# A change to a kernel

A Trainium2 kernel in raw Bass. Each change is traced through the code before it is run; then its result is given, and at the end why.

## The inputs

From the reference program:

~~~python
kernel_name = 'mk_conv_preact_d4_conv_nhwc256_r4_b1da8f'
~~~

The reference program's inputs, by name, type and shape:

~~~text
x: float32 [2, 64, 64, 64]
L0_conv_gcn_weight: float32 [256, 256]
L0_conv_gcn_bias: float32 [256]
L0_conv_gcn_qw: float32 [64, 256]
L0_conv_gcn_qb: float32 [64]
L0_conv_gcn_kw: float32 [64, 256]
L0_conv_gcn_kb: float32 [64]
L0_conv_gcn_vw: float32 [256, 256]
L0_conv_gcn_vb: float32 [256]
L0_conv_qw: float32 [64, 256]
L0_conv_qb: float32 [64]
L0_conv_kw: float32 [64, 256]
L0_conv_kb: float32 [64]
L0_conv_vw: float32 [256, 256]
L0_conv_vb: float32 [256]
L1_conv_W_in: float32 [256, 64]
L1_conv_W_conv: float32 [128, 1, 4]
L1_conv_b_conv: float32 [128]
L1_conv_W_xproj: float32 [36, 128]
L1_conv_W_dt: float32 [128, 4]
L1_conv_b_dt: float32 [128]
L1_conv_A_log: float32 [128, 16]
L1_conv_D_param: float32 [128]
L1_conv_W_out: float32 [64, 128]
L1_conv_gamma: float32 [64]
L1_conv_beta: float32 [64]
L2_conv_t_norm_w: float32 [2, 64]
L2_conv_t_Win: float32 [2, 64, 296]
L2_conv_t_Wconv: float32 [2, 160, 4]
L2_conv_t_bconv: float32 [2, 160]
L2_conv_t_dt_bias: float32 [2, 8]
L2_conv_t_A_log: float32 [2, 8]
L2_conv_t_D: float32 [2, 8]
L2_conv_t_gn_w: float32 [2, 128]
L2_conv_t_Wout: float32 [2, 128, 64]
L2_conv_b_norm_w: float32 [2, 64]
L2_conv_b_Win: float32 [2, 64, 296]
L2_conv_b_Wconv: float32 [2, 160, 4]
L2_conv_b_bconv: float32 [2, 160]
L2_conv_b_dt_bias: float32 [2, 8]
L2_conv_b_A_log: float32 [2, 8]
L2_conv_b_D: float32 [2, 8]
L2_conv_b_gn_w: float32 [2, 128]
L2_conv_b_Wout: float32 [2, 128, 64]
L3_conv_t_norm_w: float32 [2, 64]
L3_conv_t_Win: float32 [2, 64, 296]
L3_conv_t_Wconv: float32 [2, 160, 4]
L3_conv_t_bconv: float32 [2, 160]
L3_conv_t_dt_bias: float32 [2, 8]
L3_conv_t_A_log: float32 [2, 8]
L3_conv_t_D: float32 [2, 8]
L3_conv_t_gn_w: float32 [2, 128]
L3_conv_t_Wout: float32 [2, 128, 64]
L3_conv_b_norm_w: float32 [2, 64]
L3_conv_b_Win: float32 [2, 64, 296]
L3_conv_b_Wconv: float32 [2, 160, 4]
L3_conv_b_bconv: float32 [2, 160]
L3_conv_b_dt_bias: float32 [2, 8]
L3_conv_b_A_log: float32 [2, 8]
L3_conv_b_D: float32 [2, 8]
L3_conv_b_gn_w: float32 [2, 128]
L3_conv_b_Wout: float32 [2, 128, 64]
~~~

## The kernel

This version passes the check below. Parts that the changes do not touch are left out, as marked.

~~~python
from contextlib import ExitStack
import concourse.bass as bass
from concourse import mybir
F32 = mybir.dt.float32
BF16 = mybir.dt.bfloat16
ALU = mybir.AluOpType
ACT = mybir.ActivationFunctionType
AX = mybir.AxisListType
NB, L, CH = 2, 64, 64
P = NB * CH
TOK = L * L
BANK = 512
# ... lines 13 to 15 left out
PADL = L + 3
# ... lines 17 to 35 left out
    return sum(n for _, n in cols)
# ... lines 37 to 42 left out
def program(nc, x, consts, pool_sel, state_sel, l0w, l1w, callw, out):
    ctx = ExitStack()
    with ctx:
        sems = {}
        def sb(name, cols):
            return ctx.enter_context(nc.sbuf_tensor(name, [128, cols], F32))[:, :]
        def sg(name):
            if name not in sems:
                sems[name] = ctx.enter_context(nc.semaphore(name))
            return sems[name]
        class Order:
            def __init__(self, eng, name, base=0):
                self.eng, self.name, self.base, self.n = eng, name, base, 0
            def __call__(self, ins):
                self.n += 1
                ins.then_inc(sg(self.name), 1)
                self.eng.wait_ge(sg(self.name), self.base + self.n)
        bank = [ctx.enter_context(nc.psum_tensor(f"bank{i}", [128, BANK], F32))[:, :] for i in range(8)]
        X = sb("X", TOK)
        Y = sb("Y", TOK)
        XP = sb("XP", 1 + L * PADL + 7)
        XN = XP[:, 0:TOK]
        Z2 = sb("Z2", 2 * TOK)
        O = sb("O", TOK)
        SS = sb("SS", TOK)
# ... lines 68 to 76 stand in the diff
            a, b = Cs[name]
            return cst[0:parts, a:b]
        ident = C("ident")
        XN3, O3, Y3 = (t.rearrange("p (i j) -> p i j", j=L) for t in (XN, O, Y))
        Z24 = Z2.rearrange("p (h i j) -> p h i j", h=2, j=L)
# ... lines 82 to 85 left out
            return t3[:, 8 * g:8 * g + 8, :]
        def grid(t):
# ... lines 88 to 94 stand in the diff
        SEQS = 8 * PADL
        X2 = [work[:, 1024 * i:1024 * i + 1024] for i in range(2)]
        XS = [[work[:, 2048 + SEQS * (2 * i + b):2048 + SEQS * (2 * i + b + 1)] for b in range(2)] for i in range(2)]
        BB = work[:, 4192:5216]
# ... lines 99 to 106 stand in the diff
        DK = [SQ[:, 3072:3584], SQ[:, 3584:4096], O[:, 3072:3584]]
# ... lines 108 to 130 stand in the diff
        selBC = Z2[:, 6144:8192].bitcast(BF16)
        parts = [work[:, a:a + 256].bitcast(BF16) for a in (2560, 5632)]
        dt1, u1, z1 = ([SQ[:, a:a + 512], work[:, b:b + 512]] for a, b in ((3584, 3584), (2048, 4096), (2560, 4608)))
        rest = work[:, 3072:3584]
        hs = [Z2[:, 512 * i:512 * i + 512] for i in range(4)]
        c_copy = [Z2[:, 2048 + 512 * i:2560 + 512 * i] for i in range(4)]
# ... lines 137 to 149 left out
        def rounds(eng, mod_pre, call, mod_post):
# ... lines 151 to 155 left out
                mod_post(m)
        def every(tau, period, offset, count):
# ... lines 158 to 163 stand in the diff
                front(s, 0)
            for t in range(-2, NK1 * S1 + 5):
# ... lines 166 to 171 left out
        def _(sp):
            sp.dma_start(cst, consts).then_inc(sg("constants_loaded"), 16)
            for b in range(NB):
                sp.dma_start(Otok[:, :, b, :], x_tok[b].rearrange("(t p) c -> p t c", p=128)).then_inc(
                    sg("x_loaded"), 16)
            sp.dma_start(w0, l0w).then_inc(sg("stage0_weights_loaded"), 16)
            sp.dma_start(poolS, pool_sel).then_inc(sg("stage0_weights_loaded"), 16)
            sp.dma_start(w1, l1w).then_inc(sg("stage1_weights_loaded"), 16)
            sp.dma_start(stateS, state_sel).then_inc(sg("stage1_weights_loaded"), 16)
            for d in range(2):
                sp.dma_start(raws[d], callw[d]).then_inc(sg(f"block_weights_loaded{d}"), 16)
            def call(m, n, d, c):
                def rows_of_x(g):
                    sp.wait_ge(sg("normed"), c * 8 + g + 1)
                    if g >= 2:
                        sp.wait_ge(sg("x_projected"), c * 16 + 2 * (g - 1))
                        sp.wait_ge(sg("bc_projected"), c * 8 + g - 1)
                    a = SEQS * g
                    for b in range(NB):
                        own, dst = XP[64 * b:64 * b + 64, :], XS[g % 2][b]
                        sp.dma_start(dst[0:64, :], own[:, a + 1:a + 1 + SEQS]).then_inc(sg(f"x_rows{g % 2}"), 16)
                        sp.dma_start(dst[64:128, :], own[:, a:a + SEQS]).then_inc(sg(f"x_rows{g % 2}"), 16)
                def rows_of_decay(g):
# ... lines 195 to 224 stand in the diff
                    rows_of_x(g)
                    rows_of_decay(g)
                if c + 2 < 8:
                    sp.wait_ge(sg(f"block_done{d}"), m * 2 + n + 1)
                    sp.dma_start(raws[d], callw[c + 2]).then_inc(sg(f"block_weights_loaded{d}"), 16)
            rounds(sp, lambda m: None, call, lambda m: None)
            for b in range(NB):
                sp.wait_ge(sg("out_turned"), 8)
                sp.dma_start(out_tok[b].rearrange("(t p) c -> p t c", p=128), Otok[:, :, b, :]).then_inc(
                    sg("output_stored"), 16)
            sp.wait_ge(sg("output_stored"), 32)
# ... lines 236 to 240 left out
        def _(pe):
            mm, tr = nc.tensor.matmul, nc.tensor.transpose
            def groupnorm(g):
                pe.wait_ge(sg("gn_sum"), g + 1)
                mm(bank[7][:, 0:1], C("pair"), small[:, 0:1], start=True, stop=True).then_inc(sg("gn_mean"), 1)
                pe.wait_ge(sg("gn_square"), g + 1)
                mm(bank[7][:, 8:9], C("pair"), small[:, 2:3], start=True, stop=True).then_inc(sg("gn_var"), 1)
# ... lines 248 to 332 left out
            def stage1():
# ... lines 334 to 356 left out
                def slot(t):
                    k, s = t // S1, t % S1
                    tb, ta = t + 2, t - 3
                    if tb < NK1 * S1:
# ... lines 361 to 367 left out
                        mm(bank[4 + tb % 2], selBC[0:96, one:one + 128], part, start=True, stop=True).then_inc(
# ... lines 369 to 371 left out
                        mm(bank[6], selBC[0:96, 2048 + one:2176 + one], part, start=True, stop=True).then_inc(
# ... lines 373 to 396 left out
            def call(m, n, d, c):
                raw = raws[d]
                def W(name):
                    a, b = Ws[name]
                    return raw[:, a:b]
                for g in range(NGROUP):
                    pe.wait_ge(sg(f"squared{g % 2}"), c * 4 + g // 2 + 1)
                    j = 32 * (g % 4)
                    last = mm(bank[g // 4][j:j + 32, :], C("mean2"), SQ[:, BANK * g:BANK * g + BANK], start=True,
# ... lines 406 to 408 left out
                for g in range(NGROUP):
                    pe.wait_ge(sg("norm_scale"), c * 2 + g // 4 + 1)
                    if g == 6:
                        pe.wait_ge(sg("norm_log"), c * 2 + 2)
                    j = 32 * (g % 4)
# ... lines 414 to 426 stand in the diff
                        last = mm(bank[2][32 * g:32 * g + 32, :], W("wdt")[:, 16 - 16 * x_:48 - 16 * x_],
# ... lines 428 to 437 stand in the diff
                        if k >= 1:
                            pe.wait_ge(sg("x_ready"), c * 16 + k)
                        mm(bank[3], ones_b[0:32, :], bias_x[0:32, :], start=True, stop=False, skip_group_check=True)
                    for j in (2 * half, 2 * half + 1):
                        q = (4 * k + j) % 8
                        for at, w in ((3, wxa), (1, wxb)):
                            for b in range(NB):
                                last = mm(bank[3][64 * b:64 * b + 64, 128 * j:128 * j + 128],
                                          XS[(k // 2) % 2][b][:, PADL * q + at:PADL * q + at + L], w, start=False,
                                          stop=(at == 1), tile_position=(0, 64 * b), skip_group_check=True)
                    if half == 1:
                        last.then_inc(sg("x_projected"), 1)
                def project_bc(g):
                    pe.wait_ge(sg(f"x_rows{g % 2}"), (c * 4 + g // 2 + 1) * 64)
                    if g >= 1:
                        pe.wait_ge(sg("gm_ready"), c * 8 + g)
                    for t, at in ((0, 3), (1, 1)):
                        for j in range(4):
                            src = XS[g % 2][j % 2].rearrange("p (q l) -> p q l", l=PADL)[:, :, at:at + L]
                            last = mm(bank[6][32 * j:32 * j + 32, :], wbc[t][:, 32 * j:32 * j + 32], src,
                                      start=(t == 0), stop=(t == 1), tile_position=(0, 32 * j),
                                      skip_group_check=True)
                    last.then_inc(sg("bc_projected"), 1)
                def scores(g):
                    pe.wait_ge(sg("bc_ready"), c * 8 + g + 1)
# ... lines 463 to 466 left out
                def decay_logs(u):
# ... lines 468 to 470 left out
                    rows = LHS[r][:, 2 * a:2 * a + 128]
                    if u % 8 == 0:
                        pe.wait_ge(sg(f"decay_cols{r}"), (c * 4 + u // 16 + 1) * 96)
                        pe.wait_ge(sg(f"decay_rows{r}"), (c * 4 + u // 16 + 1) * 192)
                    if u >= 1:
                        pe.wait_ge(sg("d2_copied"), c * L + u)
                    mm(bank[2], rows[32:64, :], cols[32:64, :, :], start=True, stop=True,
# ... lines 478 to 480 left out
                    mm(bank[u % 2], rows[0:32, :], cols[0:32, :, :], start=True, stop=True,
                       tile_position=(0, 0)).then_inc(sg("decay_logs1"), 1)
                def y(u):
# ... lines 484 to 490 stand in the diff
                    xs = X2[k % 2][:, 256 * j:256 * j + 256]
                    for hd in range(2):
                        for by, first_ in ((Dhalf, True), (MM[u % 2], False)):
                            for h4 in range(4):
                                h = 4 * hd + h4
                                a = 256 * hd + 64 * j
                                last = mm(bank[4 + k % 2][32 * h4:32 * h4 + 32, a:a + 64],
# ... lines 498 to 501 left out
                def sum_squares(g):
# ... lines 503 to 510 stand in the diff
                    for hd in range(2):
# ... lines 512 to 531 stand in the diff
            stage0()
# ... lines 533 to 537 left out
        def _(act):
            A = nc.scalar.activation
            def groupnorm(g):
                act.wait_ge(sg("gn_centre"), g + 1)
                A(SQ, X, ACT.Square, bias=small[:, 1:2], accum_out=small[:, 2:3]).then_inc(sg("gn_square"), 1)
                act.wait_ge(sg("gn_var"), g + 1)
                A(small[:, 3:4], bank[7][:, 8:9], ACT.Ln, bias=C("eps5")).then_inc(sg("gn_log"), 1)
                act.wait_ge(sg("gn_log"), g + 1)
                A(small[:, 4:5], small[:, 3:4], ACT.Exp, scale=-0.5).then_inc(sg("gn_scale"), 1)
            def softplus_exp(prefix, v, e, r, base):
# ... lines 548 to 550 left out
                A(e, e, ACT.Exp, scale=-1.0).then_inc(sg(prefix + "_e"), 1)
                act.wait_ge(sg(prefix + "_e"), base + 1)
                A(r, e, ACT.Ln, bias=C("two")).then_inc(sg(prefix + "_log"), 1)
                act.wait_ge(sg(prefix + "_log"), base + 1)
                A(r, r, ACT.Exp, scale=-1.0).then_inc(sg(prefix + "_exp"), 1)
            act.wait_ge(sg("constants_loaded"), 16)
            for k in range(1, 8, 2):
                act.wait_ge(sg("in_turned"), k + 1)
                A(X[:, BANK * k:BANK * k + BANK], bank[k], ACT.Copy).then_inc(sg("x_placed"), 1)
            groupnorm(0)
            act.wait_ge(sg("stage0_dve"), DVE0.index("neg") + 1)
            A(SQ[0:16, 1344:1360], SQ[0:16, 1344:1360], ACT.Exp, bias=small[0:16, 9:10],
              accum_out=small[0:16, 10:11]).then_inc(sg("stage0_act"), 1)
            act.wait_ge(sg("stage0_dve"), DVE0.index("neg2") + 1)
            A(SQ[:, 1856:1872], SQ[:, 1856:1872], ACT.Exp, bias=small[:, 13:14],
              accum_out=small[:, 14:15]).then_inc(sg("stage0_act"), 1)
# ... lines 567 to 575 left out
            def stage(f, tp, b):
                cols = XN3[:, :, f * J1:f * J1 + J1].rearrange("p i j -> p j i")
                A(st[64 * tp:64 * tp + 64, J1 * b:J1 * b + J1, 3 + tp:3 + L],
                  cols[64 * b:64 * b + 64, :, 0:L - tp], ACT.Copy).then_inc(sg("s1_staged"), 1)
            def front(s, f):
                par = f % 2
                if s == 1:
                    act.wait_ge(sg("s1_front_x"), f + 1)
                    A(t, bank[0], ACT.Tanh, bias=hb, scale=0.5).then_inc(sg("s1_tanh_x"), 1)
                if s == 2:
                    act.wait_ge(sg("s1_tanh_x"), f + 1)
                    A(bank[0], bank[0], ACT.Identity, bias=hb, scale=0.5).then_inc(sg("s1_half_x"), 1)
# ... lines 588 to 609 left out
                if s == 11:
                    act.wait_ge(sg("s1dt_e"), f + 1)
                    A(w1_, w0_, ACT.Ln, bias=C("two")).then_inc(sg("s1dt_log"), 1)
                    act.wait_ge(sg("s1dt_log"), f + 1)
                    A(bank[0], w1_, ACT.Exp, scale=-1.0).then_inc(sg("s1dt_exp"), 1)
# ... lines 615 to 617 left out
            def slot(t_):
                k, s = t_ // S1, t_ % S1
                te = t_ + 2
                if te < NK1 * S1:
# ... lines 622 to 624 left out
                    A(c_copy[te % 4], bank[6], ACT.Copy).then_inc(sg("s1_c_copied"), 1)
# ... lines 626 to 629 left out
                    A(dA[te % 2][:, :, 1:L], dt1[(te // S1) % 2].rearrange("p (s l) -> p s l", l=L)[:, :, 1:L],
                      ACT.Exp, scale=negA[:, te % S1:te % S1 + 1]).then_inc(sg("s1_dA"), 1)
                if next_front(t_) is not None:
                    front(s, next_front(t_))
                if k >= 1 and s == 4:
                    act.wait_ge(sg("s1_out"), k)
                    A(O3[:, :, (k - 1) * J1:k * J1].rearrange("p i j -> p j i"),
                      bank[1][:, 0:256].rearrange("p (j i) -> p j i", i=L), ACT.Copy).then_inc(sg("s1_stored"), 1)
# ... lines 638 to 641 left out
            for ch, at in enumerate(chunks):
                act.wait_ge(sg("ln_centred"), ch + 1)
                A(SQ[:, at], O[:, at], ACT.Square).then_inc(sg("ln_square"), 1)
            for ch, at in enumerate(chunks):
                act.wait_ge(sg("ln_var"), ch + 1)
                A(SS[:, at], bank[ch], ACT.Ln, bias=C("eps5")).then_inc(sg("ln_log"), 1)
                act.wait_ge(sg("ln_log"), ch + 1)
                A(SS[:, at], SS[:, at], ACT.Exp, scale=-0.5).then_inc(sg("ln_scale"), 1)
            def call(m, n, d, c):
                raw = raws[d]
                def W(name):
                    a, b = Ws[name]
                    return raw[:, a:b]
                nc.scalar.preload_act_table_set(LN_EXP)
                act.wait_ge(sg(f"block_weights_loaded{d}"), (m * 2 + n) * 16 + 16)
                A(expA, W("alog"), ACT.Exp).then_inc(sg("expA_ready"), 1)
                act.wait_ge(sg("y_ready"), y_value(m, n, d))
                for g in range(0, NGROUP, 2):
                    A(grid(SQ[:, BANK * g:BANK * g + BANK]), group_of(Y3, d, g), ACT.Square).then_inc(
                        sg("squared0"), 1)
                for half in range(2):
                    act.wait_ge(sg("norm_ms"), c * 2 + half + 1)
                    A(scale2[half], bank[half], ACT.Ln, bias=C("eps6")).then_inc(sg("norm_log"), 1)
# ... lines 665 to 686 stand in the diff
                        act.wait_ge(sg("decay_logs2"), c * L + u + 1)
                        if u >= 2:
                            act.wait_ge(sg("decay_least"), c * L + u - 1)
                        A(D2C[u % 2], bank[2], ACT.Copy).then_inc(sg("d2_copied"), 1)
                    u = tau + 1
# ... lines 692 to 713 stand in the diff
                        if g >= 1:
                            act.wait_ge(sg("squares_psum"), c * 8 + g)
                        for hd in range(2):
                            last = A(squares[hd], Z2[:, TOK * hd + BANK * g:TOK * hd + BANK * g + BANK], ACT.Square)
                        last.then_inc(sg("gated_squared"), 1)
                    g = every(tau, 8, 13, NGROUP)
                    if g is not None:
                        act.wait_ge(sg("squares_psum"), c * 8 + g + 1)
                        A(gate, bank[7], ACT.Ln, bias=C("eps6x4")).then_inc(sg("gate_log"), 1)
                        act.wait_ge(sg("gate_log"), c * 8 + g + 1)
                        A(gate, gate, ACT.Exp, scale=-0.5).then_inc(sg("gate_scale"), 1)
            rounds(act, lambda m: groupnorm(m + 2), call, lambda m: None)
            for k in range(1, 8, 2):
                act.wait_ge(sg("out_in_psum"), k + 1)
                A(O[:, BANK * k:BANK * k + BANK], bank[k], ACT.Copy).then_inc(sg("out_turned"), 1)
        @block.gpsimd
        def _(pool):
# ... lines 731 to 754 left out
            def call(m, n, d, c):
                order = Order(pool, "split_order_p", c * 3)
                hi, mid, lo = SPLIT["F"]
# ... lines 758 to 761 left out
                g.tensor_tensor(lo, rest_p, mid, ALU.subtract).then_inc(sg("split_F"), 1)
# ... lines 763 to 774 left out
        def _(dve):
# ... lines 776 to 849 left out
            D = SS[:, 1024:2048].rearrange("p (i h) -> p i h", h=16)
# ... lines 851 to 942 left out
            def scan(t_):
# ... lines 944 to 947 left out
                v.tensor_tensor_scan(hs[t_ % 4], bank[2 + t_ % 2], dbu[t_ % 2], 0.0, ALU.mult, ALU.add).then_inc(
                    sg("s1_h"), 1)
            def read_out(k):
# ... lines 951 to 953 left out
                v.scalar_tensor_tensor(bank[1], u1[k % 2], W1("dp"), bank[7], ALU.mult, ALU.add).then_inc(
# ... lines 955 to 974 left out
            chunks = [slice(BANK * ch, BANK * ch + BANK) for ch in range(NCHUNK)]
            for ch, at in enumerate(chunks):
                dve.wait_ge(sg("ln_mean"), ch + 1)
                v.tensor_tensor(O[:, at], O[:, at], bank[ch], ALU.subtract).then_inc(sg("ln_centred"), 1)
            dve.wait_ge(sg("ln_centred"), NCHUNK)
            order = Order(dve, "ln_order")
            for ch, at in enumerate(chunks):
                dve.wait_ge(sg("ln_scale"), ch + 1)
# ... lines 983 to 988 stand in the diff
                    a, b = Ws[name]
                    return raw[:, a:b]
                dve.wait_ge(sg("y_ready"), y_value(m, n, d))
                for g in range(1, NGROUP, 2):
                    yg = group_of(Y3, d, g)
# ... lines 994 to 1004 stand in the diff
                                           ALU.mult).then_inc(sg("normed"), 1)
# ... lines 1006 to 1027 stand in the diff
                    softplus(i, DT, dte, dtr, dty, order)
                v.tensor_scalar(dL, DT, 1e-36, 0.125, ALU.max, ALU.mult).then_inc(sg("dt_bounded"), 1)
                dve.wait_ge(sg("expA_ready"), c + 1)
# ... lines 1031 to 1074 stand in the diff
                        dve.wait_ge(sg("y_psum"), c * L + 4 * (k - 1))
                    for b in range(NB):
                        h = slice(64 * b, 64 * b + 64)
                        last = v.scalar_tensor_tensor(
                            X2[k % 2].rearrange("p (n b e) -> p n b e", b=2, e=HP)[h, :, b, :],
# ... lines 1080 to 1085 stand in the diff
                        dve.wait_ge(sg("scored"), c * 8 + g)
                    for b in range(NB):
                        h = slice(32 * b, 32 * b + 32)
                        v.scalar_tensor_tensor(
                            BB[h, :].rearrange("p (u b s) -> p u b s", b=2, s=L)[:, :, b, :], grid(TBC[h, :]), 1.0,
                            grid(bank[6][h, :]), ALU.add, ALU.mult)
                def gate_c(g):
                    v.scalar_tensor_tensor(C2[0:64, :], TBC[64:128, :], 1.0, bank[6][64:128, :], ALU.add,
                                           ALU.mult).then_inc(sg("bc_ready"), 1)
                def scale_scores(g):
                    dve.wait_ge(sg("scored"), c * 8 + g + 1)
                    if g >= 2:
                        dve.wait_ge(sg("mixed"), c * L + 8 * (g - 1))
                    v.tensor_tensor(grid(GM[g % 2]), grid(bank[6]), C("diag2").unsqueeze(1).broadcast_to([128, 8, L]),
# ... lines 1100 to 1105 stand in the diff
                def add_squares(g):
                    dve.wait_ge(sg("gated_squared"), c * 8 + g + 1)
                    v.tensor_tensor(squares[0], squares[0], squares[1], ALU.add).then_inc(sg("squares_added"), 1)
                def grow(g):
                    dve.wait_ge(sg("out_psum"), c * 8 + g + 1)
                    dve.wait_ge(sg("gate_scale"), c * 8 + g + 1)
                    v.tensor_tensor(grown, bank[7], gate, ALU.mult).then_inc(sg("scaled"), 1)
# ... lines 1113 to 1119 stand in the diff
                        dve.wait_ge(sg("d2_copied"), c * L + u + 1)
# ... lines 1121 to 1135 stand in the diff
                dve.wait_ge(sg("y_ready"), y_value(m, n, d) + 1)
                v.tensor_copy(small[:, 60:61], small[:, 60:61]).then_inc(sg(f"block_done{d}"), 1)
            def entry(m):
                groupnorm(m + 2, Y, "y_ready")
            def leave(m):
                v.tensor_tensor(X, X, Y, ALU.add).then_inc(sg("x_added"), 1)
                dve.wait_ge(sg("x_added"), m + 1)
            v.memset(small[:, 60:61], 0.0)
            rounds(dve, entry, call, leave)
            v.tensor_copy(small[:, 61:62], X[:, 0:1]).then_inc(sg("x_final"), 1)
            for k in range(0, 8, 2):
                dve.wait_ge(sg("out_in_psum"), k + 1)
                v.tensor_copy(O[:, BANK * k:BANK * k + BANK], bank[k]).then_inc(sg("out_turned"), 1)
def _constants():
# ... lines 1150 to 1183 left out
    lo = (5 * l) // 21
# ... lines 1185 to 1206 left out
def _pack(cols, given):
# ... lines 1208 to 1210 left out
    for name, a in given.items():
        lo, hi = at[name]
# ... lines 1213 to 1250 left out
def _block(norm_w, Win, Wconv, bconv, dt_bias, A_log, D, gn_w, Wout):
# ... lines 1252 to 1270 left out
    for hd in range(2):
        wz = np.zeros((2, 64, 4, 2, 16), np.float32)
        wo = np.zeros((4, 2, 16, 2, 64), np.float32)
# ... lines 1274 to 1281 left out
    g["alog"], g["dh"] = np.tile(A_log, 16), np.broadcast_to(D, (128, 8))
# ... lines 1283 to 1307 left out
~~~

## The check

Each version is built for the chip and then run in the instruction-level simulator with its race detector on. The run must end, and the outputs must be finite and agree with the reference within bounds. A version can fail by a data race, a semaphore race, a deadlock, NaN or inf, wrong values, a read of memory that it has not written, or a refusal by the build. The simulator fills memory that was never written with NaN and refuses most reads of bytes that still belong to an earlier tile.

## Change 1, to the kernel above

~~~diff
--- before.py
+++ after.py
@@ -68,9 +68,9 @@
         SQ = sb("SQ", TOK)
         cst = sb("constants", width(CONST_COLS))
         raws = [sb(f"block_weights{i}", width(CALL_COLS)) for i in range(2)]
-        FW = sb("folded_weights", 1856)
+        FW2 = [sb(f"folded_weights{i}", 1856) for i in range(2)]
         small = sb("small", 64)
-        extra = sb("extra", 3072 + 512)
+        extra = sb("extra", 2304 + 512)
         work = sb("work", WORK)
         Cs, Ws, W0s, W1s = spans(CONST_COLS), spans(CALL_COLS), spans(L0_COLS), spans(L1_COLS)
         def C(name, parts=128):
@@ -88,7 +88,7 @@
             return t.rearrange("p (q l) -> p q l", l=L)
         def xn_group(g):
             return XP3[:, 8 * g:8 * g + 8, 3:3 + L]
-        cols_dram = nc.dram_tensor("decay_cols_kept", (2, 3, 128, 512), BF16, kind="Internal").ap()
+        cols_dram = nc.dram_tensor("decay_cols_kept", (3, 128, 512), BF16, kind="Internal").ap()
         squares = [O[:, BANK * h:BANK * h + BANK] for h in range(2)]
         gate, grown = O[:, 1024:1536], O[:, 1536:2048]
         D2C = [O[:, 2048 + BANK * i:2560 + BANK * i] for i in range(2)]
@@ -99,8 +99,8 @@
         LHS = [work[:, 5216 + 512 * i:5728 + 512 * i].bitcast(BF16) for i in range(2)]
         RHS = [SS[:, 2048 * i:2048 * i + 2048].bitcast(BF16) for i in range(2)]
         SPLIT = {name: [extra[:, 256 * (3 * i + j):256 * (3 * i + j) + 256].bitcast(BF16) for j in range(3)]
-                 for i, name in enumerate("FEPQ")}
-        C2 = extra[:, 3072:3584]
+                 for i, name in enumerate("FPQ")}
+        C2 = extra[:, 2304:2816]
         TX, TBC = SQ[:, 0:512], SQ[:, 512:1024]
         GM = [SQ[:, 1024 + 512 * i:1536 + 512 * i] for i in range(2)]
         MM = [SQ[:, 2048 + 512 * i:2560 + 512 * i] for i in range(2)]
@@ -108,23 +108,20 @@
         scale2 = [O[:, 512 * i:512 * i + 512] for i in range(2)]
         wide = [2, 3, 4, 5, 6, 7, 0, 1]
         DT, dte, dtr, dty = (O[:, 512 * i:512 * i + 512] for i in range(4))
-        dA_, dF, dE, dL = (O[:, 2048 + 512 * i:2560 + 512 * i] for i in range(4))
+        dA_, dF, dL = (O[:, 2048 + 512 * i:2560 + 512 * i] for i in range(3))
         dP, dQ, rest_v, rest_p = (SQ[:, 2048 + 512 * i:2560 + 512 * i] for i in range(4))
-        rest_e = SQ[:, 1536:2048]
-        tz = [dte, dtr, dty]
-        def z_place(i):
-            return (i % 3, (4, 5, 7)[i % 3]) if i < 8 else (2, 7)
-        Z_SLOTS = {-8: (3, 4), -7: (5, 6), -6: (7,), -5: (8,), -3: (9,), -1: (10,), 1: (11,), 3: (12,), 5: (13,),
-                   7: (14,), 9: (15,)}
-        wxa, wxb = FW[:, 0:128], FW[:, 128:256]
-        wbc = [FW[:, 256 + 128 * t:384 + 128 * t] for t in range(2)]
-        wog = [FW[:, 512 + 128 * h:640 + 128 * h] for h in range(2)]
-        Dhalf = FW[:, 768:1280]
-        bias_x = FW[:, 1280:1536].bitcast(BF16)
-        ones_b = FW[:, 1536:1600].bitcast(BF16)
-        bias_hi, bias_mid = (FW[:, 1600 + 64 * i:1664 + 64 * i].bitcast(BF16) for i in range(2))
-        bias_rest = FW[:, 1728:1856]
-        expA, hbbc = small[:, 16:17], small[:, 56:57]
+        tz = O[:, 3584:4096]
+        z_banks = [4, 5, 7, 0, 1]
+        def folded(c):
+            FW = FW2[c % 2]
+            wx = [FW[:, 128 * t:128 * t + 128] for t in range(2)]
+            wbc = [FW[:, 256 + 128 * t:384 + 128 * t] for t in range(2)]
+            wog = [FW[:, 512 + 128 * h:640 + 128 * h] for h in range(2)]
+            bias = [FW[:, 1600 + 64 * i:1664 + 64 * i].bitcast(BF16) for i in range(2)]
+            return (wx, wbc, wog, FW[:, 768:1280], FW[:, 1280:1536].bitcast(BF16), bias, FW[:, 1728:1856],
+                    small[:, 56 + c % 2:57 + c % 2])
+        ones_b = FW2[0][:, 1536:1600].bitcast(BF16)
+        expA = small[:, 16:17]
         w0, w1 = Y[:, 0:width(L0_COLS)], Y[:, 2320:2320 + width(L1_COLS)]
         assert width(L0_COLS) <= 2320 and 2320 + width(L1_COLS) <= TOK
         poolS, stateS = Z2[:, 0:2048], Z2[:, 2048:2048 + 4096]
@@ -158,6 +155,19 @@
             i, r = divmod(tau - offset, period)
             return i if r == 0 and 0 <= i < count else None
         LAST, FIRST = L + 16, -9
+        def decay_rows(eng, g, k, name):
+            for j in range(3):
+                l0 = 32 * k + 6 + 8 * j
+                for b in range(NB):
+                    rows = slice(16 * g + 8 * b, 16 * g + 8 * b + 8)
+                    eng.dma_start(LHS[g % 2][l0:l0 + 8, :].rearrange("p (u b l) -> p u b l", b=2, l=L)[:, :, b, :],
+                                  SPLIT[name][j][rows, :].rearrange("h (u l) -> h u l", l=L)).then_inc(
+                        sg(f"decay_rows{g % 2}"), 16)
+        def z_at(i):
+            return slice(TOK * (i % 2) + BANK * (i // 2), TOK * (i % 2) + BANK * (i // 2) + BANK)
+        def z_due(tau):
+            i, r = divmod(tau + 2, 4)
+            return i if r == 0 and 0 <= i < 16 else None
         RH, RC = 4, 4
         def slots_of_states(slot, front):
             for s in range(S1):
@@ -195,30 +205,27 @@
                     if g >= 2:
                         sp.wait_ge(sg("decay_logs1"), c * L + 8 * (g - 1))
                         sp.wait_ge(sg("decay_logs2"), c * L + 8 * (g - 1))
-                    for k, (name, ready) in enumerate((("P", "split_P"), ("Q", "split_Q"))):
-                        if g == 0:
-                            sp.wait_ge(sg(ready), c + 1)
-                        for j in range(3):
-                            l0 = 32 * k + 6 + 8 * j
-                            for b in range(NB):
-                                rows = slice(16 * g + 8 * b, 16 * g + 8 * b + 8)
-                                sp.dma_start(LHS[g % 2][l0:l0 + 8, :].rearrange("p (u b l) -> p u b l", b=2, l=L)[
-                                    :, :, b, :], SPLIT[name][j][rows, :].rearrange("h (u l) -> h u l", l=L)).then_inc(
-                                    sg(f"decay_rows{g % 2}"), 16)
                     if g == 0:
-                        sp.wait_ge(sg("decay_stored"), (c + 1) * 96)
-                    for k in range(2):
-                        for j in range(3):
-                            r0 = 32 * k + 2 * j
-                            sp.dma_start(RHS[g % 2][r0:r0 + 2, :], cols_dram[k, j, 16 * g:16 * g + 16, :].rearrange(
-                                "(b h) n -> b (h n)", h=8)).then_inc(sg(f"decay_cols{g % 2}"), 16)
+                        sp.wait_ge(sg("split_P"), c + 1)
+                    decay_rows(sp, g, 0, "P")
+                    if g > 0:
+                        sp.wait_ge(sg("split_Q"), c + 1)
+                        decay_rows(sp, g, 1, "Q")
+                    if g == 0:
+                        sp.wait_ge(sg("decay_stored"), (c + 1) * 48)
+                    for j in range(3):
+                        kept = cols_dram[j, 16 * g:16 * g + 16, :]
+                        sp.dma_start(RHS[g % 2][2 * j:2 * j + 2, :], kept.rearrange("(b h) n -> b (h n)", h=8)).then_inc(
+                            sg(f"decay_cols{g % 2}"), 16)
+                        sp.dma_start(RHS[g % 2][32 + 2 * j:34 + 2 * j, :].rearrange("b (n l) -> b n l", l=L)[:, :, 1:L],
+                                     kept.rearrange("(b h) (u l) -> b (h u) l", h=8, l=L)[:, :, 0:L - 1]).then_inc(
+                            sg(f"decay_cols{g % 2}"), 16)
                 rows_of_x(0)
                 rows_of_x(1)
                 sp.wait_ge(sg("zeroed"), 1)
-                for k, (name, ready) in enumerate((("F", "split_F"), ("E", "split_E"))):
-                    sp.wait_ge(sg(ready), c + 1)
-                    for j in range(3):
-                        sp.dma_start(cols_dram[k, j], SPLIT[name][j]).then_inc(sg("decay_stored"), 16)
+                sp.wait_ge(sg("split_F"), c + 1)
+                for j in range(3):
+                    sp.dma_start(cols_dram[j], SPLIT["F"][j]).then_inc(sg("decay_stored"), 16)
                 rows_of_decay(0)
                 rows_of_decay(1)
                 for g in range(2, NGROUP):
@@ -414,13 +421,12 @@
                     mm(bank[wide[g]], C("widen")[j:j + 32, :], scale2[g // 4][j:j + 32, :], start=True, stop=True,
                        tile_position=(j, 0)).then_inc(sg("norm_wide"), 1)
                 pe.wait_ge(sg(f"block_weights_loaded{d}"), (m * 2 + n) * 16 + 16)
+                (wxa, wxb), wbc, wog, Dhalf, bias_x, _, _, _ = folded(c)
                 def z(i):
-                    t, to = z_place(i)
-                    if i >= 8:
-                        pe.wait_ge(sg("z_ready"), c * 16 + i)
-                    elif i >= 3:
-                        pe.wait_ge(sg("z_ready"), c * 16 + (i - 2))
-                    mm(bank[to], W(f"wz{i % 2}"), xn_group(i // 2), start=True, stop=True).then_inc(sg("z_psum"), 1)
+                    if i >= 5:
+                        pe.wait_ge(sg("z_copied"), c * 16 + (i - 4))
+                    mm(bank[z_banks[i % 5]], W(f"wz{i % 2}"), xn_group(i // 2), start=True, stop=True).then_inc(
+                        sg("z_psum"), 1)
                 for g in range(4):
                     pe.wait_ge(sg("normed"), c * NCHUNK + 2 * g + 2)
                     for x_ in range(2):
@@ -428,10 +434,9 @@
                                   xn_group(2 * g + x_), start=(x_ == 0), stop=(x_ == 1), tile_position=(0, 32 * g),
                                   skip_group_check=True)
                 last.then_inc(sg("dt_psum"), 1)
-                for i in range(3):
+                for i in range(5):
                     z(i)
                 pe.wait_ge(sg("folded"), c + 1)
-                pe.wait_ge(sg("dt_added"), c + 1)
                 def project_x(k, half):
                     if half == 0:
                         pe.wait_ge(sg(f"x_rows{k // 2 % 2}"), (c * 4 + k // 4 + 1) * 64)
@@ -484,7 +489,6 @@
                     k, j = u // 4, u % 4
                     if j == 0:
                         pe.wait_ge(sg("x_ready"), c * 16 + k + 1)
-                        pe.wait_ge(sg("z_ready"), c * 16 + 8)
                         if k >= 2:
                             pe.wait_ge(sg("gated"), c * 16 + k - 1)
                     pe.wait_ge(sg("mixed"), c * L + u + 1)
@@ -503,8 +507,6 @@
                     pe.wait_ge(sg("squares_added"), c * 8 + g + 1)
                     if g >= 1:
                         pe.wait_ge(sg("scaled"), c * 8 + g)
-                    else:
-                        pe.wait_ge(sg("z_ready"), c * 16 + 16)
                     mm(bank[7], C("ssum"), squares[0], start=True, stop=True).then_inc(sg("squares_psum"), 1)
                 def project_out(g):
                     pe.wait_ge(sg("gate_log"), c * 8 + g + 1)
@@ -512,20 +514,25 @@
                         last = mm(bank[7], wog[hd], Z2[:, TOK * hd + BANK * g:TOK * hd + BANK * g + BANK],
                                   start=(hd == 0), stop=(hd == 1))
                     last.then_inc(sg("out_psum"), 1)
+                project_bc(0)
+                project_x(0, 0)
+                project_x(0, 1)
+                for i in range(5, 16):
+                    z(i)
+                pe.wait_ge(sg("z_copied"), c * 16 + 16)
+                pe.wait_ge(sg("dt_added"), c + 1)
                 for tau in range(FIRST, LAST):
                     if 0 <= tau - 1 < L:
                         y(tau - 1)
                     if 0 <= tau + 3 < L:
                         decay_logs(tau + 3)
-                    for i in Z_SLOTS.get(tau, ()):
-                        z(i)
                     for half in range(2):
                         k = every(tau, 4, half - 6, 16)
-                        if k is not None:
+                        if k is not None and k > 0:
                             project_x(k, half)
                     for offset, work_ in ((-8, project_bc), (-4, scores), (12, sum_squares), (14, project_out)):
                         g = every(tau, 8, offset, NGROUP)
-                        if g is not None:
+                        if g is not None and (g > 0 or offset != -8):
                             work_(g)
             turn_in()
             groupnorm(0)
@@ -665,22 +672,33 @@
                     act.wait_ge(sg("norm_log"), c * 2 + half + 1)
                     A(scale2[half], scale2[half], ACT.Exp, scale=-0.5).then_inc(sg("norm_scale"), 1)
                 softplus_exp("dt", DT, dte, dtr, c)
+                def copy_z(i):
+                    act.wait_ge(sg("z_psum"), c * 16 + i + 1)
+                    A(Z2[:, z_at(i)], bank[z_banks[i % 5]], ACT.Copy).then_inc(sg("z_copied"), 1)
+                for i in range(5):
+                    copy_z(i)
                 act.wait_ge(sg("dt_bounded"), c + 1)
                 A(dL, dL, ACT.Ln).then_inc(sg("dL_ready"), 1)
-                for j, (src, ready) in enumerate(((dE, "dE_ready"), (rest_e, "rest_E"))):
-                    act.wait_ge(sg(ready), c + 1)
-                    A(SPLIT["E"][j], src, ACT.Copy).then_inc(sg("cast_E"), 1)
-                def z(i):
-                    t, at_ = z_place(i)
-                    act.wait_ge(sg("z_psum"), c * 16 + i + 1)
-                    if i >= 8:
-                        act.wait_ge(sg("z_ready"), c * 16 + i)
-                    elif i >= 3:
-                        act.wait_ge(sg("z_ready"), c * 16 + (i - 2))
-                    A(tz[t], bank[at_], ACT.Tanh, scale=0.5).then_inc(sg("z_tanh"), 1)
-                for i in range(3):
-                    z(i)
+                def tanh_x(k):
+                    act.wait_ge(sg("x_projected"), c * 16 + k + 1)
+                    if k >= 1:
+                        act.wait_ge(sg("x_ready"), c * 16 + k)
+                    A(TX, bank[3], ACT.Tanh, scale=0.5).then_inc(sg("x_tanh"), 1)
+                def tanh_bc(g):
+                    act.wait_ge(sg("bc_projected"), c * 8 + g + 1)
+                    if g >= 1:
+                        act.wait_ge(sg("bc_ready"), c * 8 + g)
+                    A(TBC, bank[6], ACT.Tanh, bias=hbbc, scale=0.5).then_inc(sg("bc_tanh"), 1)
+                    act.wait_ge(sg("bc_tanh"), c * 8 + g + 1)
+                    A(bank[6], bank[6], ACT.Identity, bias=W("bbc")).then_inc(sg("bc_biased"), 1)
                 act.wait_ge(sg("folded"), c + 1)
+                hbbc = folded(c)[7]
+                tanh_bc(0)
+                tanh_x(0)
+                for i in range(5, 16):
+                    copy_z(i)
+                act.wait_ge(sg("split_Q"), c + 1)
+                decay_rows(act, 0, 1, "Q")
                 for tau in range(FIRST, LAST):
                     u = tau + 2
                     if 0 <= u < L:
@@ -692,22 +710,18 @@
                     if 0 <= u < L:
                         act.wait_ge(sg("decay_least"), c * L + u + 1)
                         A(DK[u % 3], DK[u % 3], ACT.Exp).then_inc(sg("decay_ready"), 1)
-                    for i in Z_SLOTS.get(tau, ()):
-                        z(i)
                     k = every(tau, 4, -4, 16)
-                    if k is not None:
-                        act.wait_ge(sg("x_projected"), c * 16 + k + 1)
-                        if k >= 1:
-                            act.wait_ge(sg("x_ready"), c * 16 + k)
-                        A(TX, bank[3], ACT.Tanh, scale=0.5).then_inc(sg("x_tanh"), 1)
+                    if k is not None and k > 0:
+                        tanh_x(k)
                     g = every(tau, 8, -7, NGROUP)
-                    if g is not None:
-                        act.wait_ge(sg("bc_projected"), c * 8 + g + 1)
-                        if g >= 1:
-                            act.wait_ge(sg("bc_ready"), c * 8 + g)
-                        A(TBC, bank[6], ACT.Tanh, bias=hbbc, scale=0.5).then_inc(sg("bc_tanh"), 1)
-                        act.wait_ge(sg("bc_tanh"), c * 8 + g + 1)
-                        A(bank[6], bank[6], ACT.Identity, bias=W("bbc")).then_inc(sg("bc_biased"), 1)
+                    if g is not None and g > 0:
+                        tanh_bc(g)
+                    i = z_due(tau)
+                    if i is not None:
+                        act.wait_ge(sg("z_copied"), c * 16 + i + 1)
+                        if i >= 1:
+                            act.wait_ge(sg("z_ready"), c * 16 + i)
+                        A(tz, Z2[:, z_at(i)], ACT.Tanh, scale=0.5).then_inc(sg("z_tanh"), 1)
                     g = every(tau, 8, 10, NGROUP)
                     if g is not None:
                         act.wait_ge(sg("gated"), c * 16 + 2 * g + 2)
@@ -983,6 +997,46 @@
                 order(v.scalar_tensor_tensor(O[:, at], O[:, at], W1("gamma"), SS[:, at], ALU.mult, ALU.mult))
                 order(v.scalar_tensor_tensor(X[:, at], O[:, at], W1("beta"), X[:, at], ALU.add, ALU.add))
             v.memset(small[:, 59:60], 0.0).then_inc(sg("ln_done"), 1)
+            def fold(c, piece):
+                def W(name):
+                    a, b = Ws[name]
+                    return raws[c % 2][:, a:b]
+                wx, wbc, wog, Dhalf, bias_x, (bias_hi, bias_mid), bias_rest, hbbc = folded(c)
+                bx, third = W("bx")[0:32, :], [C("thirds")[0:32, j:j + 1] for j in range(3)]
+                order = Order(dve, "fold_order", c * 8 + (0, 0, 0, 3, 6, 8, 8, 8)[piece])
+                if piece == 0:
+                    dve.wait_ge(sg(f"block_weights_loaded{c % 2}"), c // 2 * 16 + 16)
+                    for t, name in enumerate(("cxa", "cxb")):
+                        v.tensor_tensor(wx[t], W("wx"), W(name), ALU.mult)
+                if piece == 1:
+                    for t, name in enumerate(("cbca", "cbcb")):
+                        v.tensor_tensor(wbc[t], W("wbc"), W(name), ALU.mult)
+                if piece == 2:
+                    order(v.tensor_copy(bias_hi[0:32, :], bx))
+                    order(v.tensor_tensor(bias_rest[0:32, :], bx, bias_hi[0:32, :], ALU.subtract))
+                    order(v.tensor_copy(bias_mid[0:32, :], bias_rest[0:32, :]))
+                if piece == 3:
+                    order(v.tensor_tensor(bias_rest[0:32, :], bias_rest[0:32, :], bias_mid[0:32, :], ALU.subtract))
+                    order(v.tensor_scalar(bias_rest[0:32, :], bias_rest[0:32, :], third[2], None, ALU.mult))
+                    order(v.tensor_scalar(bias_mid[0:32, :], bias_mid[0:32, :], third[1], None, ALU.mult))
+                if piece == 4:
+                    order(v.tensor_scalar(bias_hi[0:32, :], bias_hi[0:32, :], third[0], None, ALU.mult))
+                    order(v.tensor_tensor(bias_mid[0:32, :], bias_mid[0:32, :], bias_hi[0:32, :], ALU.add))
+                if piece == 5:
+                    v.tensor_tensor(bias_x[0:32, :].rearrange("p (u x) -> p u x", x=128),
+                                    bias_mid[0:32, :].unsqueeze(1).broadcast_to([32, 4, 128]),
+                                    bias_rest[0:32, :].unsqueeze(1).broadcast_to([32, 4, 128]), ALU.add)
+                if piece == 6:
+                    for hd in range(2):
+                        v.tensor_scalar(wog[hd], W(f"wo{hd}"), W("gnw")[:, hd:hd + 1], None, ALU.mult)
+                    v.tensor_scalar(hbbc, W("bbc"), 0.5, None, ALU.mult)
+                if piece == 7:
+                    v.scalar_tensor_tensor(Dhalf.rearrange("p (h l) -> p h l", l=L),
+                                           W("dh").unsqueeze(2).broadcast_to([128, 8, L]), 0.5,
+                                           C("stack").unsqueeze(1).broadcast_to([128, 8, L]), ALU.mult,
+                                           ALU.mult).then_inc(sg("folded"), 1)
+            for piece in range(8):
+                fold(0, piece)
             def call(m, n, d, c):
                 raw = raws[d]
                 def W(name):
@@ -994,11 +1048,6 @@
                     v.tensor_tensor(grid(SQ[:, BANK * g:BANK * g + BANK]), yg, yg, ALU.mult).then_inc(
                         sg("squared1"), 1)
                 dve.wait_ge(sg("zeroed"), 1)
-                dve.wait_ge(sg(f"block_weights_loaded{d}"), (m * 2 + n) * 16 + 16)
-                v.tensor_tensor(wxa, W("wx"), W("cxa"), ALU.mult)
-                v.tensor_tensor(wxb, W("wx"), W("cxb"), ALU.mult)
-                for tp, cw in ((0, "cbca"), (1, "cbcb")):
-                    v.tensor_tensor(wbc[tp], W("wbc"), W(cw), ALU.mult)
                 for g in range(NGROUP):
                     dve.wait_ge(sg("norm_wide"), c * NCHUNK + (g + 1))
                     v.scalar_tensor_tensor(xn_group(g), group_of(Y3, d, g), W("nw"), grid(bank[wide[g]]), ALU.mult,
@@ -1006,22 +1055,6 @@
                 dve.wait_ge(sg("normed"), c * NCHUNK + NCHUNK)
                 dve.wait_ge(sg("dt_psum"), c + 1)
                 v.tensor_scalar(DT, bank[2], W("bdt"), None, ALU.add).then_inc(sg("dt_added"), 1)
-                for hd in range(2):
-                    v.tensor_scalar(wog[hd], W(f"wo{hd}"), W("gnw")[:, hd:hd + 1], None, ALU.mult)
-                v.tensor_scalar(hbbc, W("bbc"), 0.5, None, ALU.mult)
-                order = Order(dve, "fold_order", c * 5)
-                bx, third = W("bx")[0:32, :], [C("thirds")[0:32, j:j + 1] for j in range(3)]
-                order(v.tensor_copy(bias_hi[0:32, :], bx))
-                order(v.tensor_tensor(bias_rest[0:32, :], bx, bias_hi[0:32, :], ALU.subtract))
-                order(v.tensor_copy(bias_mid[0:32, :], bias_rest[0:32, :]))
-                order(v.tensor_tensor(bias_rest[0:32, :], bias_rest[0:32, :], bias_mid[0:32, :], ALU.subtract))
-                order(v.tensor_scalar(bias_rest[0:32, :], bias_rest[0:32, :], third[2], None, ALU.mult))
-                v.tensor_scalar(bias_mid[0:32, :], bias_mid[0:32, :], third[1], None, ALU.mult)
-                v.tensor_scalar(bias_hi[0:32, :], bias_hi[0:32, :], third[0], None, ALU.mult).then_inc(
-                    sg("bias_parts"), 1)
-                dve.wait_ge(sg("bias_parts"), 2 * c + 1)
-                v.tensor_tensor(bias_mid[0:32, :], bias_mid[0:32, :], bias_hi[0:32, :], ALU.add).then_inc(
-                    sg("bias_parts"), 1)
                 order = Order(dve, "block_order", c * 17)
                 dve.wait_ge(sg("dt_exp"), c + 1)
                 for i in range(8):
@@ -1031,44 +1064,17 @@
                 order(v.tensor_scalar(dA_, DT, expA, -1.0, ALU.mult, ALU.mult))
                 v.tensor_tensor_scan(dF, C("restart"), dA_, 0.0, ALU.mult, ALU.add).then_inc(sg("dF_ready"), 1)
                 dve.wait_ge(sg("dF_ready"), c + 1)
-                v.tensor_tensor(dE, dF, dA_, ALU.subtract).then_inc(sg("dE_ready"), 1)
-                dve.wait_ge(sg("dE_ready"), c + 1)
                 dve.wait_ge(sg("dL_ready"), c + 1)
                 order(v.tensor_tensor(dP, dL, dF, ALU.subtract))
-                dve.wait_ge(sg("cast_E"), 2 * c + 1)
-                v.tensor_tensor(rest_e, dE, SPLIT["E"][0], ALU.subtract).then_inc(sg("rest_E"), 1)
-                hi, mid, lo = SPLIT["P"]
-                order(v.tensor_copy(hi, dP))
-                order(v.tensor_tensor(rest_v, dP, hi, ALU.subtract))
-                order(v.tensor_copy(mid, rest_v))
-                v.tensor_tensor(lo, rest_v, mid, ALU.subtract).then_inc(sg("split_P"), 1)
-                dve.wait_ge(sg("cast_E"), 2 * c + 2)
-                v.tensor_tensor(SPLIT["E"][2], rest_e, SPLIT["E"][1], ALU.subtract).then_inc(sg("split_E"), 1)
-                hi, mid, lo = SPLIT["Q"]
-                order(v.tensor_tensor(dQ, dL, dE, ALU.add))
-                order(v.tensor_copy(hi, dQ))
-                dve.wait_ge(sg("split_P"), c + 1)
-                order(v.tensor_tensor(rest_v, dQ, hi, ALU.subtract))
-                order(v.tensor_copy(mid, rest_v))
-                v.tensor_tensor(lo, rest_v, mid, ALU.subtract).then_inc(sg("split_Q"), 1)
-                dve.wait_ge(sg("bias_parts"), 2 * c + 2)
-                v.tensor_tensor(bias_x[0:32, :].rearrange("p (u x) -> p u x", x=128),
-                                bias_mid[0:32, :].unsqueeze(1).broadcast_to([32, 4, 128]),
-                                bias_rest[0:32, :].unsqueeze(1).broadcast_to([32, 4, 128]), ALU.add)
-                v.scalar_tensor_tensor(Dhalf.rearrange("p (h l) -> p h l", l=L),
-                                       W("dh").unsqueeze(2).broadcast_to([128, 8, L]), 0.5,
-                                       C("stack").unsqueeze(1).broadcast_to([128, 8, L]), ALU.mult,
-                                       ALU.mult).then_inc(sg("folded"), 1)
-                def gate_z(i):
-                    t, at_ = z_place(i)
-                    dve.wait_ge(sg("z_tanh"), c * 16 + (i + 1))
-                    a = TOK * (i % 2) + BANK * (i // 2)
-                    v.scalar_tensor_tensor(Z2[:, a:a + BANK], tz[t], 1.0, bank[at_], ALU.add, ALU.mult).then_inc(
-                        sg("z_ready"), 1)
-                for i in range(3):
-                    gate_z(i)
-                for name in ("split_P", "split_Q", "split_E", "split_F"):
-                    dve.wait_ge(sg(name), c + 1)
+                v.tensor_copy(grid(dQ)[:, :, 0:1], grid(dL)[:, :, 0:1])
+                order(v.tensor_tensor(grid(dQ)[:, :, 1:L], grid(dL)[:, :, 1:L], grid(dF)[:, :, 0:L - 1], ALU.add))
+                for name, src, ready in (("P", dP, "split_P"), ("Q", dQ, "split_Q")):
+                    hi, mid, lo = SPLIT[name]
+                    order(v.tensor_copy(hi, src))
+                    order(v.tensor_tensor(rest_v, src, hi, ALU.subtract))
+                    order(v.tensor_copy(mid, rest_v))
+                    v.tensor_tensor(lo, rest_v, mid, ALU.subtract).then_inc(sg(ready), 1)
+                    dve.wait_ge(sg(ready), c + 1)
                 def gate_x(k):
                     dve.wait_ge(sg("x_tanh"), c * 16 + k + 1)
                     if k >= 2:
@@ -1080,6 +1086,10 @@
                             TX[h, :].rearrange("p (n e) -> p n e", e=HP), 1.0,
                             bank[3][h, :].rearrange("p (n e) -> p n e", e=HP), ALU.add, ALU.mult)
                     last.then_inc(sg("x_ready"), 1)
+                def gate_z(i):
+                    dve.wait_ge(sg("z_tanh"), c * 16 + (i + 1))
+                    v.scalar_tensor_tensor(Z2[:, z_at(i)], tz, 1.0, Z2[:, z_at(i)], ALU.add, ALU.mult).then_inc(
+                        sg("z_ready"), 1)
                 def gate_b(g):
                     dve.wait_ge(sg("bc_biased"), c * 8 + g + 1)
                     if g >= 1:
@@ -1100,6 +1110,7 @@
                                     ALU.mult).then_inc(sg("gm_ready"), 1)
                 def gate_y(k):
                     dve.wait_ge(sg("y_psum"), c * L + 4 * k + 4)
+                    dve.wait_ge(sg("z_ready"), c * 16 + 2 * (k // 2) + 2)
                     z = Z2.rearrange("p (h n) -> p h n", h=2)[:, :, 256 * k:256 * k + 256]
                     v.tensor_tensor(z, bank[4 + k % 2].rearrange("p (h n) -> p h n", h=2), z, ALU.mult).then_inc(
                         sg("gated"), 1)
@@ -1113,7 +1124,13 @@
                     dve.wait_ge(sg("scaled"), c * 8 + g + 1)
                     yq = group_of(Y3, d, g)
                     v.tensor_tensor(yq, yq, grid(grown), ALU.add).then_inc(sg("grown"), 1)
+                gate_b(0)
+                gate_c(0)
+                gate_x(0)
+                dve.wait_ge(sg("split_F"), c + 1)
                 for tau in range(FIRST, LAST):
+                    if 32 <= tau < 40 and c + 1 < 8:
+                        fold(c + 1, tau - 32)
                     u = tau + 2
                     if 0 <= u < L:
                         dve.wait_ge(sg("decay_logs1"), c * L + u + 1)
@@ -1121,15 +1138,16 @@
                         if u >= 3:
                             dve.wait_ge(sg("mixed"), c * L + u - 2)
                         v.tensor_tensor(DK[u % 3], bank[u % 2], D2C[u % 2], ALU.min).then_inc(sg("decay_least"), 1)
-                    for i in Z_SLOTS.get(tau, ()):
+                    i = z_due(tau)
+                    if i is not None:
                         gate_z(i)
                     for offset, work_ in ((-3, gate_x), (5, gate_y)):
                         k = every(tau, 4, offset, 16)
-                        if k is not None:
+                        if k is not None and (k > 0 or offset != -3):
                             work_(k)
                     for offset, work_ in ((-6, gate_b), (-5, gate_c), (-2, scale_scores), (11, add_squares), (15, grow)):
                         g = every(tau, 8, offset, NGROUP)
-                        if g is not None:
+                        if g is not None and (g > 0 or offset > -5):
                             work_(g)
                 dve.wait_ge(sg("grown"), c * NGROUP + NGROUP)
                 v.tensor_copy(small[:, 62:63], small[:, 60:61]).then_inc(sg("y_ready"), 1)
~~~

### Trace

1. Inventory by hunk.
- Buffers: `FW` becomes `FW2` (two of 1856 columns); `extra` shrinks by 768 columns.
- DRAM and aliases: `cols_dram` loses its E half, `SPLIT` loses "E", `C2` moves to 2304:2816. `dL` moves to O[3072:3584], `tz` is O[3584:4096], z uses banks 4, 5, 7, 0, 1.
- Helpers: `folded(c)`, `decay_rows`, `z_at`, `z_due`.
- SP: P rows for all groups, Q rows only for g > 0; E columns are read as shifted F columns.
- PE: five early z, then bc(0), x(0), z 5 to 15; several `z_ready` waits leave.
- ACT: `copy_z`, `tanh_x`, `tanh_bc`, Q row DMAs of group 0, late z tanh.
- DVE: `fold` in eight pieces ahead of need, E work removed, `gate_z` in place, early gate_b/c/x.

2. Space. Growth is 1856 - 768 = 1088 floats, 4352 bytes per partition. X, Y, XP (4296), Z2, O, SS, SQ, small, FW2 (3712) and extra (2816) come to 39560 floats; with work of at least 6240 that is 45800. The widths of constants and raws are left out, so the total cannot be formed; 7448 floats stay for them within 208 KiB.

3. Does the shifted F equal E? The scan with `restart` gives F; old E = F - dA_, which is F[l-1] for l > 0 and 0 at l = 0. The destination is [2, 64, 63] from column 1. `kept` is [16, 512], and "(h u)" merges with strides 512 and 64 over 8 values of u, giving [2, 64, 64] cut to 63. Shapes and order agree. `dQ` column 0 is dL and the rest dL + F[l-1], the same as dL + E.

4. Who writes column 0 of each 64 in RHS rows 32 to 37? Formerly the E DMA did, with 0. Now only the setup behind `zeroed` can, and those lines are left out. SP waits `zeroed` before its first column DMA. No printed line of a call writes SS otherwise, so a zero put there would last. The printed text neither shows nor contradicts that memset; this stays the main unproven point.

5. DMA counts. `decay_stored`: 3 x 16 = 48 per call, and the wait is (c+1)*48. Columns: 3 x 2 x 16 = 96 per group. Rows: 2 x 3 x 2 x 16 = 192 per group, for g = 0 half from SP and half from ACT. PE waits for (c*4 + u//16 + 1) * 192. Could g = 2 increments fill that count for g = 0? SP issues g = 2 only after `decay_logs1` reaches c*64+8, and PE's first log needed all 192. Only the full total is ever awaited, as the Trainium skill's DMA page on the semaphore's 16 requires.

6. ACT's new DMA reads SPLIT["Q"] after `split_Q` c+1 and writes LHS[0] rows 38 to 61. The last reader is the previous call's `decay_logs2` matmul, which ACT awaited at u = 55. SP's P rows follow `split_P`, which DVE signals after having awaited the previous call's logs. ACT is an HWDGE issuer, and this is a plain copy without cast.

7. Vector splits. `order` starts at c*17. Formerly 1 + 1 + 3 + 4 = 9 followed softplus; now dA_, dP, dQ, 3, 3 is also 9. The base holds. The unordered `tensor_copy` of dQ column 0 precedes an ordered write; is it visible to the `hi` copy? The next DVE op, with its semaphore wait, stands between them, and the skill's Vector page says a semaphore or one intervening op removes the stale read.

8. Fold. Order counts: piece 2 runs 0 to 3, piece 3 from 3 to 6, piece 4 from 6 to 8; the base c*8 fits. `folded` becomes 1 before call 0, then c+2 during call c; users wait for c+1. At call 0, tau 32, fold(1) awaits `block_weights_loaded1` >= 16, loaded at the start. At call 3, fold(4) awaits 4//2*16+16 = 48 on raws[0]; SP issued that load after call 2's `block_done0`, before its own call 3 work. No cycle. In call 7 `c + 1 < 8` stops it.

9. Does fold(c+1) overwrite something in use? It writes FW2[(c+1)%2] and small 56 or 57. The last readers were in call c-1, whose `grown` followed project_out(7). `ones_b` at 1536:1600 lies between bias_x (ends 1536) and bias_hi (starts 1600). fold(0) now precedes DVE's `zeroed` wait; hidden setup could name only ones_b in this buffer, since the name `FW` is gone, and that range is disjoint. Other uses of small 57, if any, stand in left-out lines; stage 1 has ended by then.

10. PSUM. z(0..4) come after `normed` c*8+8, so all wide banks, 0 and 1 included, are read. z(5) needs `z_copied` c*16+1 for bank 4; z(15) needs 11 copies for bank 4 again. Before the loop PE waits for all 16 copies, which replaces the removed waits for y (banks 4, 5) and sum_squares (7), and also covers the logs (0, 1). `dt_added` moved later, but bank 2 is first written by decay_logs(0) in the loop; bc(0) and x(0) use banks 6 and 3. No bank × quadrant is shared.

11. Z2 and tz. `copy_z` overwrites Z2 after `z_psum`, which PE raises after the former call's project_out. ACT tanh(i) at tau 4i-2 waits `z_ready` i, so single tz is free; DVE gate_z(i) waits `z_tanh` i+1. gate_y(1), tau 9, needs z_ready 2, from tau 2. gate_y(15), tau 65, needs 16, from tau 58. Column block k lies in pair k//2, matching 2*(k//2)+2. Squares follow `gated`.

12. O and SQ aliases. dL shares O[3072:3584] with DK[2], first written at u = 2, after DVE's own dQ. D2C[1] covers dF; ACT writes it after logs that depend on `decay_stored`, thus on `split_F`. rest_p is DK[1]; DVE waits `split_F` before the loop. TX and TBC use SQ[0:1024], whose squares PE read long before.

13. Deadlock at the prologue. ACT: five copies (PE needs only normed), `dt_bounded`, `dL_ready`, folded, bc, x, copies, split_Q. DVE reaches split_Q before gate_b(0), so ACT's wait is met. PE's bc(0) needs rows of x, which SP issues before waiting on split_F. The loop guards skip exactly bc(0), x(0) halves, tanh 0, gate_b/c 0 and gate_x 0; gate_y(0) and scale_scores(0) remain, as offsets 5 and -2 pass. No wait closes a cycle.

14. Weighing. No fault follows from the printed lines. The riskiest new access is the matmul read of RHS column 0 in rows 32 to 37, closed only by the unprinted setup behind `sp.wait_ge(sg("zeroed"), 1)`. Next is Z2 reuse, closed by `z_psum` and `z_copied`. The forecast is a pass, with wrong values or a read of unwritten data as the remainder.

Verdict before the run: it passes the check (chance of passing: 82 in 100).

### Result

The version passed the check. It also gave the right result on a Trainium2 chip.

## Why change 1 passed

A near version deadlocked:

~~~text
DeadlockException: Deadlock detected!
simulate(): machine quiescent with 44 timeline(s) still parked — deadlock:
  core 0 I-21958: parked on SemWait { wait: SyncWait { sync_type: semaphore, id: 216, ant_name: Some("dt_bounded"), wait_mode: sem_ge_imm, wait_value: Some(2), wait_reg: None }, receive_overhead_ns: 8 }
  core 0 I-27253: parked on SemWait { wait: SyncWait { sync_type: semaphore, id: 227, ant_name: Some("dF_ready"), wait_mode: sem_ge_imm, wait_value: Some(2), wait_reg: None }, receive_overhead_ns: 35 }
[cut]
~~~

From that version to this one:

~~~diff
--- before.py
+++ after.py
@@ -1056,5 +1056,5 @@
                 dve.wait_ge(sg("dt_psum"), c + 1)
                 v.tensor_scalar(DT, bank[2], W("bdt"), None, ALU.add).then_inc(sg("dt_added"), 1)
-                order = Order(dve, "block_order", c * 18)
+                order = Order(dve, "block_order", c * 17)
                 dve.wait_ge(sg("dt_exp"), c + 1)
                 for i in range(8):
~~~

The change rewrites the chain behind `Order(dve, "block_order", c * 17)`, and it could most easily have broken in that count. `Order` increments a semaphore and then waits for `self.base + self.n`, so the base must equal all the increments of earlier calls. The printed ordered operations are `dA_`, `dP`, `dQ`, and three each in the P and Q splits: 9. The old text also had 9 (1 + 1 + 3 + 4). The other 8 must come from the eight `softplus(..., order)` calls, whose body is left out. The near version's failure fits a per-call total of 17.

With `c * 18`, call 0 is unaffected, since its base is 0. In call 1 the semaphore stands at 17. The first ordered instruction makes it 18, while the Vector queue waits for 19. That queue can issue nothing more, so the second `dt_bounded` and `dF_ready` increments never come. The message shows exactly these waits, each with value 2, which is c + 1 at c = 1. They belong to ACT's `dt_bounded` wait and likely to a `dF_ready` consumer in left-out lines. The Vector queue's own wait is not in the printed part of the message.

The rule comes from the code. The passing version ran correctly in the simulator and on the chip; the near version's chip run is not run.

The trace in hindsight. Step 7 decided the place where the near version failed: "is also 9. The base holds." The recount gives 9 before and after, and the remaining 8 rested on the left-out `softplus` body. Step 4 rested on the left-out setup behind `zeroed`; the correct result on the chip and in the simulator settles that column 0 holds what the matmul needs. Step 2's 39560, 45800 and 7448 recount correctly, and the successful build settles the unseen widths. Step 9 left other uses of small 57 open, and the pass shows no harm there. Step 8's fold counts, 3 + 3 + 2 = 8, match its base `c * 8`. Step 13 found no cycle, which the completed run bears out.

To carry over. When an edit adds or removes operations in a chain that waits on a cumulative semaphore with a per-call base, recount the increments per call and compare them with the multiplier. A base that is too large first blocks in the second call, because the first call's base is 0.
